# A change to a kernel

A Trainium2 kernel in Tile for eight cores. Each change is traced through the code before it is run; then its result is given, and at the end why.

## The inputs

From the reference program:

~~~python
kernel_name = 'mk_prb_d1_jaxref_r4_d80e76'
~~~

The reference program's inputs, by name, type and shape, before any split over the cores:

~~~text
L0_attn_x: bfloat16 [8, 1024, 256]
L0_attn_Wq: bfloat16 [256, 512]
L0_attn_Wk: bfloat16 [256, 512]
L0_attn_Wv: bfloat16 [256, 256]
L0_attn_Wo: bfloat16 [256, 256]
L0_attn_lambda_q1: bfloat16 [16]
L0_attn_lambda_k1: bfloat16 [16]
L0_attn_lambda_q2: bfloat16 [16]
L0_attn_lambda_k2: bfloat16 [16]
L0_attn_gamma: bfloat16 [256]
L0_attn_beta: bfloat16 [256]
L0_ffn_q_node_w: bfloat16 [15, 256]
L0_ffn_q_node_b: bfloat16 [15]
L0_ffn_q_w1: bfloat16 [16, 256, 64]
L0_ffn_q_b1: bfloat16 [16, 64]
L0_ffn_q_w2: bfloat16 [16, 64, 256]
L0_ffn_q_b2: bfloat16 [16, 256]
L0_ffn_k_node_w: bfloat16 [15, 256]
L0_ffn_k_node_b: bfloat16 [15]
L0_ffn_k_w1: bfloat16 [16, 256, 64]
L0_ffn_k_b1: bfloat16 [16, 64]
L0_ffn_k_w2: bfloat16 [16, 64, 256]
L0_ffn_k_b2: bfloat16 [16, 256]
L0_ffn_v_node_w: bfloat16 [15, 256]
L0_ffn_v_node_b: bfloat16 [15]
L0_ffn_v_w1: bfloat16 [16, 256, 64]
L0_ffn_v_b1: bfloat16 [16, 64]
L0_ffn_v_w2: bfloat16 [16, 64, 256]
L0_ffn_v_b2: bfloat16 [16, 256]
~~~

## The kernel

This version passes the check below.

~~~python
import math
import concourse.bass as bass
from concourse import mybir
from concourse.masks import make_identity
_SH = (("core_a", "core_b", "hbm"), None, None)
def input_shard_spec():
    return {"L0_attn_x": _SH}
BF = mybir.dt.bfloat16
F32 = mybir.dt.float32
OP = mybir.AluOpType
AF = mybir.ActivationFunctionType
AX = mybir.AxisListType
P = 128
BIG = float(2.0**100)
LAMBDA_INIT = 0.8 - 0.6 * math.exp(-0.3 * 11)
ATTN_SCALE = 0.25
SAFE = 68.0
CYCLE_PE_NS = 1390.0
def kernel(tc, ins, outs):
    nc = tc.nc
    from contextlib import ExitStack
    with ExitStack() as ctx:
        _body(ctx, tc, nc, ins, outs[0])
def _body(ctx, tc, nc, ins, out):
    V, S, G, T = nc.vector, nc.scalar, nc.gpsimd, nc.tensor
    const = ctx.enter_context(tc.sbuf_pool(name="const", bufs=1))
    hp = ctx.enter_context(tc.sbuf_pool(name="hid", bufs=1))
    wk = ctx.enter_context(tc.sbuf_pool(name="work", bufs=2))
    pp = ctx.enter_context(tc.sbuf_pool(name="probs", bufs=10))
    psS = ctx.enter_context(tc.psum_pool(name="psS", bufs=3))
    psF = ctx.enter_context(tc.psum_pool(name="psF", bufs=2))
    def A(k):
        t = ins["L0_" + k]
        return t[tuple(slice(None) for _ in t.shape)]
    xr = const.tile([P, 8, 256], BF, name="xr")
    xv = A("attn_x")[0].rearrange("(p t) d -> p t d", t=8)
    wq = hp.tile([P, 2, 512], BF, name="wq", offset=40960)
    wkk = hp.tile([P, 2, 512], BF, name="wkk", offset=43008)
    nc.sync.dma_start(out=xr[:, 0:4, :], in_=xv[:, 0:4, :])
    nc.scalar.dma_start(out=xr[:, 4:8, :], in_=xv[:, 4:8, :])
    nc.sync.dma_start(out=wq[:], in_=A("attn_Wq").rearrange("(ko p) m -> p ko m", p=P))
    nc.scalar.dma_start(out=wkk[:], in_=A("attn_Wk").rearrange("(ko p) m -> p ko m", p=P))
    ident = const.tile([P, P], BF, name="ident")
    make_identity(nc, ident[:])
    wv = const.tile([P, 2, 256], BF, name="wv")
    wo = const.tile([P, 2, 256], BF, name="wo")
    nc.sync.dma_start(out=wv[:], in_=A("attn_Wv").rearrange("(ko p) m -> p ko m", p=P))
    nodes = const.tile([45, 256], BF, name="nodes")
    nbB = const.tile([P, 45], BF, name="nbB")
    lamv = const.tile([P, 4, 16], BF, name="lamv")
    for f, p in enumerate("kvq"):
        nc.sync.dma_start(out=nodes[15 * f : 15 * f + 15, :], in_=A(f"ffn_{p}_node_w"))
        nc.sync.dma_start(out=nbB[:, 15 * f : 15 * f + 15], in_=A(f"ffn_{p}_node_b").partition_broadcast(P))
    for n, k in enumerate(("lambda_q1", "lambda_k1", "lambda_q2", "lambda_k2")):
        nc.sync.dma_start(out=lamv[:, n, :], in_=A("attn_" + k).partition_broadcast(P))
    w1, w2, b2x, lx = {}, {}, {}, {}
    for f, p in enumerate("kvq"):
        w1[f] = const.tile([P, 2, 16, 64], BF, name=f"w1{p}")
        b2x[f] = const.tile([96, 256], BF, name=f"b2x{p}")
        lx[f] = const.tile([96, 1024], BF, name=f"lx{p}")
        for ko in range(2):
            nc.sync.dma_start(
                out=w1[f][:, ko, :, :],
                in_=A(f"ffn_{p}_w1")[:, ko * P : (ko + 1) * P, :].rearrange("l p h -> p l h"),
            )
        if f == 1:
            w2[f] = const.tile([P, 8, 256], BF, name=f"w2{p}")
            nc.sync.dma_start(
                out=w2[f][:], in_=A(f"ffn_{p}_w2").rearrange("l h d -> (l h) d").rearrange("(m p) d -> p m d", p=P)
            )
    gam = const.tile([P, 256], BF, name="gam")
    bet = const.tile([P, 256], BF, name="bet")
    nc.sync.dma_start(out=wo[:], in_=A("attn_Wo").rearrange("(ko p) m -> p ko m", p=P))
    nc.sync.dma_start(out=gam[:], in_=A("attn_gamma").partition_broadcast(P))
    nc.sync.dma_start(out=bet[:], in_=A("attn_beta").partition_broadcast(P))
    ones = const.tile([P, P], BF, name="ones")
    G.memset(ones[:], 1.0)
    mhalf = const.tile([P, 8], F32, name="mhalf")
    G.memset(mhalf[:], -0.5)
    I32 = mybir.dt.int32
    evn = const.tile([P, 2], F32, name="evn")
    id4 = ident[:].rearrange("p (j c) -> p j c", c=32)
    for s in range(2):
        V.tensor_reduce(out=evn[:, s : s + 1], in_=id4[:, :, 16 * s : 16 * s + 16], axis=AX.XY, op=OP.add)
    def rsqrt(out_, var, n, tag):
        v = wk.tile([P, n], F32, name=f"rv{tag}")
        V.tensor_scalar(out=v[:], in0=var, scalar1=1e-5, scalar2=None, op0=OP.add)
        G.tensor_tensor(out=out_, in0=v[:], in1=mhalf[:, 0:n], op=OP.pow)
        return v
    st = const.tile([P, 8, 6], F32, name="st")
    mv = const.tile([P, 8, 2], F32, name="mv")
    rstd = const.tile([P, 8], F32, name="rstd")
    zz = const.tile([P, 3, 8], F32, name="zz")
    std, negm = zz[:, 0, :], zz[:, 1, :]
    nmr = const.tile([P, 8], F32, name="nmr")
    xn = hp.tile([P, 8, 256], BF, name="xn", offset=32768)
    xT = const.tile([P, 2, 1024], BF, name="xT")
    xnT = const.tile([P, 2, 1024], BF, name="xnT")
    epsv = {}
    def ln_stats(h, ts_):
        for t in ts_:
            V.bn_stats(out=st[:, t, :], in_=xr[:, t, :])
        for t in range(4 * h, 4 * h + 4):
            V.bn_aggr(out=mv[:, t, :], in_=st[:, t, :])
        t4 = slice(4 * h, 4 * h + 4)
        epsv[h] = rsqrt(rstd[:, t4], mv[:, t4, 1], 4, "a")
    def ln_apply(h):
        t4 = slice(4 * h, 4 * h + 4)
        if h == 0:
            V.scalar_tensor_tensor(out=nmr[:, t4], in0=mv[:, t4, 0], scalar=-1.0, in1=rstd[:, t4], op0=OP.mult, op1=OP.mult)
        for t in range(4 * h, 4 * h + 4):
            if t % 2 == 0 and h == 0:
                S.activation(out=xn[:, t, :], in_=xr[:, t, :], func=AF.Identity, scale=rstd[:, t : t + 1], bias=nmr[:, t : t + 1])
            else:
                V.tensor_scalar(
                    out=xn[:, t, :], in0=xr[:, t, :], scalar1=mv[:, t, 0:1], scalar2=rstd[:, t : t + 1],
                    op0=OP.subtract, op1=OP.mult,
                )
    def ln_std(h):
        t4 = slice(4 * h, 4 * h + 4)
        V.tensor_tensor(out=std[:, t4], in0=epsv[h][:], in1=rstd[:, t4], op=OP.mult)
    def warm(n):
        ps = psF.tile([P, 512], F32, name="F")
        for _ in range(n):
            T.matmul(ps[:], ident[:], xr[:, 0:2, :].rearrange("p a b -> p (a b)"), start=True, stop=True)
    def tr_half(src, dst, h):
        ps = psF.tile([P, 2, 512], BF, name="F")
        for t in range(4):
            for ko in range(2):
                T.transpose(ps[:, ko, t * P : (t + 1) * P], src[:, 4 * h + t, ko * P : (ko + 1) * P], ident[:])
        V.tensor_copy(out=dst[:, :, h * 512 : (h + 1) * 512], in_=ps[:])
    QT = [const.tile([P, 4, 1024], BF, name=f"QT{s}") for s in range(2)]
    KT = const.tile([P, 4, 1024], BF, name="KT")
    Vx = const.tile([P, 8, 16, 17], BF, name="Vx")
    qm = const.tile([P, 4, 2], F32, name="qm")
    km = const.tile([P, 4], F32, name="km")
    def proj_mm(w, i, h):
        ps = psF.tile([P, 512], F32, name="F")
        for ko in range(2):
            T.matmul(ps[:], w[:, ko, i * P : (i + 1) * P], xnT[:, ko, h * 512 : (h + 1) * 512], start=ko == 0, stop=ko == 1)
        return ps
    def proj_k(i, h, eng=None):
        ps = proj_mm(wkk, i, h)
        dst = KT[:, i, h * 512 : (h + 1) * 512]
        if eng is S:
            S.activation(out=dst, in_=ps[:], func=AF.Copy)
        else:
            V.tensor_copy(out=dst, in_=ps[:])
    def proj_q0(h):
        ps = proj_mm(wq, 0, h)
        sl = slice(h * 512, (h + 1) * 512)
        V.tensor_scalar(out=QT[0][:, 0, sl], in0=ps[:], scalar1=evn[:, 0:1], scalar2=None, op0=OP.mult)
        if h == 0:
            ln_apply(1)
        V.tensor_scalar(out=QT[1][:, 0, sl], in0=ps[:], scalar1=evn[:, 1:2], scalar2=None, op0=OP.mult)
    def proj_q(i, h):
        ps = proj_mm(wq, i, h)
        sl = slice(h * 512, (h + 1) * 512)
        qu = wk.tile([P, 512], BF, name="qu")
        V.tensor_copy(out=qu[:], in_=ps[:])
        for s in range(2):
            G.tensor_scalar(out=QT[s][:, i, sl], in0=qu[:], scalar1=evn[:, s : s + 1], scalar2=1.0, op0=OP.mult, op1=OP.mult)
    bad = const.tile([P, 1], F32, name="bad")
    badi = const.tile([P, 1], I32, name="badi")
    attn_fb = const.tile([P, 8, 256], BF, name="attn_fb")
    grp = const.tile([P, 8], F32, name="grp")
    def score_bound():
        V.tensor_reduce(out=grp[:], in_=ident[:].rearrange("p (g c) -> p g c", c=16), axis=AX.X, op=OP.add)
        for i in range(4):
            for s in range(2):
                V.tensor_reduce(out=qm[:, i, s : s + 1], in_=QT[s][:, i, :], axis=AX.X, op=OP.max, apply_absolute_value=True)
                yield 50
        for i in range(4):
            V.tensor_reduce(out=km[:, i : i + 1], in_=KT[:, i, :], axis=AX.X, op=OP.max, apply_absolute_value=True)
            yield 50
        qx = wk.tile([P, 4], F32, name="qx", bufs=1)
        V.tensor_tensor(out=qx[:], in0=qm[:, :, 0], in1=qm[:, :, 1], op=OP.max)
        V.tensor_tensor(out=qx[:], in0=qx[:], in1=km[:], op=OP.mult)
        px = wk.tile([P, 4, 8], BF, name="px", bufs=1)
        V.tensor_tensor(
            out=px[:], in0=qx[:].unsqueeze(2).to_broadcast([P, 4, 8]), in1=grp[:].unsqueeze(1).to_broadcast([P, 4, 8]), op=OP.mult
        )
        yield 200
        ps = psF.tile([P, 512], F32, name="F")
        T.matmul(ps[:, 0:32], ones[:], px[:].rearrange("p a b -> p (a b)"), start=True, stop=True)
        V.tensor_reduce(out=bad[:], in_=ps[:, 0:32], axis=AX.X, op=OP.max)
        V.tensor_scalar(out=bad[:], in0=bad[:], scalar1=SAFE / ATTN_SCALE, scalar2=None, op0=OP.is_gt)
        V.tensor_copy(out=badi[:], in_=bad[:])
        yield 50
    bound = score_bound()
    def fallback():
        flag = nc.values_load(badi[0:1, 0:1], min_val=0, max_val=1)
        with tc.If(flag > 0):
            with tc.For_i(0, 8, hint_engines=()) as t, tc.For_i(0, 4, hint_engines=()) as i, tc.For_i(0, 4, hint_engines=()) as j:
                for s in range(2):
                    qh = wk.tile([P, P], BF, name="qh")
                    V.tensor_tensor(
                        out=qh[:], in0=QT[s][:, bass.ds(i, 1), bass.ds(t * P, P)].rearrange("p a b -> p (a b)"),
                        in1=grp[:, bass.ds(j * 2 + s, 1)].to_broadcast([P, P]), op=OP.mult,
                    )
                    m2 = wk.tile([P, 2], F32, name="fm2")
                    s2 = wk.tile([P, 2], F32, name="fs2")
                    nm = wk.tile([P, 1], F32, name="nm")
                    pf = wk.tile([P, 1024], BF, name="pf")
                    ssum = wk.tile([P, 1], F32, name="ssum")
                    for done in range(2):
                        for h in range(2):
                            sl = slice(h * 512, (h + 1) * 512)
                            ps = psF.tile([P, 512], F32, name="F")
                            T.matmul(ps[:], qh[:], KT[:, bass.ds(i, 1), sl].rearrange("p a b -> p (a b)"), start=True, stop=True)
                            if not done:
                                V.tensor_reduce(out=m2[:, h : h + 1], in_=ps[:], axis=AX.X, op=OP.max)
                            else:
                                S.activation(out=pf[:, sl], in_=ps[:], func=AF.Exp, bias=nm[:], scale=ATTN_SCALE, accum_out=s2[:, h : h + 1])
                        if not done:
                            V.tensor_tensor(out=nm[:], in0=m2[:, 0:1], in1=m2[:, 1:2], op=OP.max)
                            V.tensor_scalar(out=nm[:], in0=nm[:], scalar1=-ATTN_SCALE, scalar2=None, op0=OP.mult)
                    V.tensor_tensor(out=ssum[:], in0=s2[:, 0:1], in1=s2[:, 1:2], op=OP.add)
                    V.reciprocal(out=ssum[:], in_=ssum[:])
                    if s == 1:
                        V.tensor_tensor(out=ssum[:], in0=ssum[:], in1=lam[:], op=OP.mult)
                    pt = psF.tile([P, 8, P], BF, name="F")
                    for kt in range(8):
                        T.transpose(pt[:, kt, :], pf[:, kt * P : (kt + 1) * P], ident[:])
                    ptS = wk.tile([P, 8, P], BF, name="ptS")
                    V.tensor_copy(out=ptS[:], in_=pt[:])
                    po = psF.tile([P, 512], F32, name="F")
                    for kt in range(8):
                        T.matmul(
                            po[:, 0:16], ptS[:, kt, :], Vx[:, kt, bass.ds(i * 4 + j, 1), 0:16].rearrange("p a b -> p (a b)"),
                            start=kt == 0, stop=kt == 7,
                        )
                    of = wk.tile([P, 16], F32, name=f"of{s}")
                    V.tensor_scalar(out=of[:], in0=po[:, 0:16], scalar1=ssum[:], scalar2=None, op0=OP.mult)
                    if s == 0:
                        of0 = of
                V.tensor_tensor(
                    out=attn_fb[:, bass.ds(t, 1), bass.ds(i * 64 + j * 16, 16)],
                    in0=of0[:].unsqueeze(1), in1=of[:].unsqueeze(1), op=OP.subtract,
                )
    def guard(t0, n, c0, c1):
        V.copy_predicated(
            out=attn[:, t0 : t0 + n, c0:c1], mask=badi[:].unsqueeze(2).to_broadcast([P, n, c1 - c0]), data=attn_fb[:, t0 : t0 + n, c0:c1]
        )
    lam = const.tile([P, 1], F32, name="lam")
    ones3 = const.tile([P, 3, 96], BF, name="ones3")
    RB = const.tile([96, P], BF, name="RB")
    def small_consts():
        id3 = ident[0:96, 0:96].rearrange("p (f c) -> p f c", c=32)
        rbm = wk.tile([96, 1], F32, name="rbm", bufs=1)
        V.tensor_reduce(out=rbm[:], in_=id3[:, 0, 18:25:3], axis=AX.X, op=OP.add)
        V.tensor_scalar(out=RB[:], in0=ones[0:96, :], scalar1=rbm[:], scalar2=None, op0=OP.mult)
        lp = wk.tile([P, 2, 16], F32, name="lp", bufs=1)
        ls = wk.tile([P, 2], F32, name="ls", bufs=1)
        le = wk.tile([P, 2], F32, name="le", bufs=1)
        lv = lamv[:].rearrange("p (a b) d -> p a b d", b=2)
        V.tensor_tensor(out=lp[:], in0=lv[:, :, 0, :], in1=lv[:, :, 1, :], op=OP.mult)
        V.tensor_reduce(out=ls[:], in_=lp[:], axis=AX.X, op=OP.add)
        S.activation(out=le[:], in_=ls[:], func=AF.Exp)
        V.tensor_tensor(out=lam[:], in0=le[:, 0:1], in1=le[:, 1:2], op=OP.subtract)
        V.tensor_scalar(out=lam[:], in0=lam[:], scalar1=LAMBDA_INIT, scalar2=None, op0=OP.add)
    def proj_v(kt2):
        ps = psF.tile([P, 2, 256], F32, name="F")
        for a in range(2):
            kt = 2 * kt2 + a
            for ko in range(2):
                T.matmul(ps[:, a, :], xnT[:, ko, kt * P : (kt + 1) * P], wv[:, ko, :], start=(a == 0 and ko == 0), stop=ko == 1, skip_group_check=True)
        V.tensor_copy(
            out=Vx[:, 2 * kt2 : 2 * kt2 + 2, :, 0:16], in_=ps[:].rearrange("p a (h d) -> p a h d", d=16)
        )
        yield 550
    nwT = const.tile([P, 2, 45], BF, name="nwT")
    cN = const.tile([P, 45], F32, name="cN")
    E = hp.tile([P, 24, 32], BF, name="E", offset=16384)
    E2 = hp.tile([P, 24, 32], BF, name="E2", offset=18432)
    ET = const.tile([96, 1024], BF, name="ET")
    E2T = const.tile([96, 1024], BF, name="E2T")
    rb = const.tile([P, 1024], F32, name="rb")
    pz = const.tile([P, 3, 3, 8], BF, name="pz")
    tf = const.tile([P, 3, 8], F32, name="tf")
    def prep_ffn():
        V.tensor_scalar(out=negm, in0=mv[:, :, 0], scalar1=-1.0, scalar2=None, op0=OP.mult)
        V.tensor_copy(out=zz[:, 2, :], in_=rstd[:])
        V.tensor_copy(out=pz[:, 0], in_=zz[:])
        V.tensor_tensor(out=tf[:], in0=zz[:], in1=pz[:, 0], op=OP.subtract)
        V.tensor_copy(out=pz[:, 1], in_=tf[:])
        V.tensor_tensor(out=tf[:], in0=tf[:], in1=pz[:, 1], op=OP.subtract)
        V.tensor_copy(out=pz[:, 2], in_=tf[:])
        ps = psF.tile([P, 2, 512], BF, name="F")
        for ko in range(2):
            T.transpose(ps[:, ko, 0:45], nodes[:, ko * P : (ko + 1) * P], ident[0:45, 0:45])
        V.tensor_copy(out=nwT[:], in_=ps[:, :, 0:45])
        yield 200, 1
        ps = psF.tile([P, 512], F32, name="F")
        for t in range(8):
            for ko in range(2):
                T.matmul(ps[:, t * 45 : (t + 1) * 45], xT[:, ko, t * P : (t + 1) * P], nwT[:, ko, :], start=(t == 0 and ko == 0), stop=ko == 1, skip_group_check=True)
        for ko in range(2):
            T.matmul(ps[:, 400:445], ones[:], nwT[:, ko, :], start=False, stop=ko == 1, skip_group_check=True)
        V.tensor_copy(out=cN[:], in_=ps[:, 400:445])
        raw = hp.tile([P, 8, 45], F32, name="raw", offset=20480)
        V.tensor_copy(out=raw[:], in_=ps[:, 0:360].rearrange("p (t n) -> p t n", n=45))
        yield 800, 1
        s1 = hp.tile([P, 8, 45], F32, name="s1", offset=0)
        s2 = hp.tile([P, 8, 45], F32, name="s2", offset=2048)
        b8 = lambda a: a.unsqueeze(1).to_broadcast([P, 8, 45])
        b45 = lambda a: a.unsqueeze(2).to_broadcast([P, 8, 45])
        V.tensor_tensor(out=s1[:], in0=b8(nbB[:]), in1=b45(std), op=OP.mult)
        V.tensor_tensor(out=s2[:], in0=b8(cN[:]), in1=b45(negm), op=OP.mult)
        V.tensor_tensor(out=s1[:], in0=s1[:], in1=s2[:], op=OP.add)
        V.tensor_tensor(out=s2[:], in0=raw[:], in1=s1[:], op=OP.add)
        bits = hp.tile([P, 24, 15], F32, name="bits", offset=4096)
        V.tensor_scalar(
            out=bits[:], in0=s2[:].rearrange("p t (f n) -> p (t f) n", n=15), scalar1=0.0, scalar2=None, op0=OP.is_ge
        )
        yield 100, 1
        prev = None
        for lv_ in range(4):
            if lv_ == 3:
                yield 100, 1
            n = 1 << lv_
            cur = hp.tile([P, 24, n, 2], F32, name=f"pl{lv_}", offset=6144 + 2048 * lv_)
            bl = bits[:, :, n - 1 : 2 * n - 1]
            if prev is None:
                V.tensor_copy(out=cur[:, :, :, 1], in_=bl)
                V.tensor_scalar(out=cur[:, :, :, 0], in0=bl, scalar1=-1.0, scalar2=1.0, op0=OP.mult, op1=OP.add)
            else:
                pv = prev[:].rearrange("p g a b -> p g (a b)")
                V.tensor_tensor(out=cur[:, :, :, 1], in0=pv, in1=bl, op=OP.mult)
                V.tensor_tensor(out=cur[:, :, :, 0], in0=pv, in1=cur[:, :, :, 1], op=OP.subtract)
            prev = cur
        sel = prev[:].rearrange("p g a b -> p g (a b)")
        yield 100, 1
        V.tensor_scalar(out=E[:, :, 0:16], in0=sel, scalar1=-1.0, scalar2=None, op0=OP.add)
        E4 = E[:].rearrange("p (t f) c -> p t f c", f=3)
        V.tensor_copy(
            out=E4[:, :, :, 16:25], in_=pz[:].rearrange("p k v t -> p t (k v)").unsqueeze(2).to_broadcast([P, 8, 3, 9])
        )
        V.tensor_copy(out=E4[:, :, :, 25], in_=pz[:, 0, 1, :].unsqueeze(2).to_broadcast([P, 8, 3]))
        sel4 = sel.rearrange("p (t f) l -> p t f l", f=3)
        E24 = E2[:].rearrange("p (t f) c -> p t f c", f=3)
        for r in range(2):
            G.tensor_tensor(
                out=E24[:, :, :, 16 * r : 16 * r + 16], in0=sel4,
                in1=pz[:, r, 0, :].unsqueeze(2).unsqueeze(3).to_broadcast([P, 8, 3, 16]), op=OP.mult,
            )
        yield 100, 2
        for src, dst in ((E, ET), (E2, E2T)):
            ps = psF.tile([P, 1024], BF, name="F")
            for t in range(8):
                T.transpose(ps[0:96, t * P : (t + 1) * P], src[:, 3 * t : 3 * t + 3, :].rearrange("p f c -> p (f c)"), ident[:])
            V.tensor_copy(out=dst[:], in_=ps[0:96, :])
            yield 550, 1
        for h in range(2):
            ps = psF.tile([P, 512], F32, name="F")
            T.matmul(ps[:], RB[:], ET[:, h * 512 : (h + 1) * 512], start=True, stop=True)
            V.tensor_copy(out=rb[:, h * 512 : (h + 1) * 512], in_=ps[:])
            yield 300
    span = [False]
    chs = hp.tile([96, 1024], BF, name="chs", offset=36864)
    cls_ = hp.tile([96, 1024], BF, name="cls", offset=38912)
    def prep_lx():
        for f, p in enumerate("kvq"):
            for r in range(2):
                nc.sync.dma_start(
                    out=lx[f][32 * f + 16 + 3 * r : 32 * f + 17 + 3 * r, :],
                    in_=A(f"ffn_{p}_b1").rearrange("l h -> (l h)").unsqueeze(0),
                )
            G.tensor_scalar(
                out=lx[f][32 * f : 32 * f + 16, :].rearrange("p (l c) -> p l c", c=64),
                in0=ident[32 * f : 32 * f + 16, 32 * f : 32 * f + 16].unsqueeze(2).to_broadcast([16, 16, 64]),
                scalar1=BIG, scalar2=1.0, op0=OP.mult, op1=OP.mult,
            )
        for h in range(2):
            ps = psF.tile([P, 512], F32, name="F")
            sl = slice(h * 512, (h + 1) * 512)
            for f in range(3):
                for ko in range(2):
                    T.matmul(
                        ps[0:96, :], ones3[:, f, :], w1[f][:, ko, 8 * h : 8 * h + 8, :].rearrange("p l h -> p (l h)"),
                        start=f == 0 and ko == 0, stop=f == 2 and ko == 1,
                    )
                if f == 1:
                    span[0] = True
                    yield 1150, 1
            V.tensor_copy(out=chs[:, sl], in_=ps[0:96, :])
            V.tensor_tensor(out=cls_[:, sl], in0=ps[0:96, :], in1=chs[:, sl], op=OP.subtract)
            span[0] = False
            yield 600, 1
        for f in range(3):
            for row, src in ((17, chs), (20, chs), (25, cls_)):
                nc.sync.dma_start(out=lx[f][32 * f + row : 32 * f + row + 1, :], in_=src[32 * f : 32 * f + 1, :])
        yield 50
    FR = mybir.dt.float32r
    hid, hv = [], []
    def alloc_hidden(f):
        if f == 1:
            hv.extend(hp.tile([P, 1024], BF, name=f"hv{m}", offset=2048 * m) for m in range(8))
        else:
            hid[:] = [hp.tile([P, 1024], FR, name=f"hid{f}{m}", offset=4096 * m) for m in range(8)]
    w2f = {}
    def w2_wide(f):
        w2f[f] = const.tile([P, 8, 256], FR, name="w2f")
        G.dma_start(
            out=w2f[f][:], in_=A("ffn_%s_w2" % "kvq"[f]).rearrange("l h d -> (l h) d").rearrange("(m p) d -> p m d", p=P)
        )
    def ffn_hidden(f):
        alloc_hidden(f)
        for m in range(8):
            if f == 2 and m == 3:
                w2_wide(2)
            for h in range(2):
                sl = slice(h * 512, (h + 1) * 512)
                ps = psF.tile([P, 512], F32, name="F")
                for ko in range(2):
                    T.matmul(
                        ps[:], w1[f][:, ko, 2 * m : 2 * m + 2, :].rearrange("p l h -> p (l h)"), xT[:, ko, sl],
                        start=ko == 0, stop=False,
                    )
                T.matmul(ps[:], lx[f][:, m * P : (m + 1) * P], ET[:, sl], start=False, stop=True)
                dst = hv[m] if f == 1 else hid[m]
                V.tensor_scalar(out=dst[:, sl], in0=ps[:], scalar1=0.0, scalar2=None, op0=OP.max)
                yield 820
    qkf = {f: [const.tile([P, 1024], FR, name=f"qk{f}{d}") for d in range(2)] for f in (0, 2)}
    def ffn_out_t(f):
        for d in range(2):
            for h in range(2):
                sl = slice(h * 512, (h + 1) * 512)
                ps = psF.tile([P, 512], F32, name="F")
                span[0] = True
                T.matmul(ps[:], b2x[f][:, d * P : (d + 1) * P], E2T[:, sl], start=True, stop=False)
                for m in range(8):
                    T.matmul(ps[:], w2f[f][:, m, d * P : (d + 1) * P], hid[m][:, sl], start=False, stop=m == 7)
                    if m in (1, 4):
                        yield 800
                if f == 0:
                    V.scalar_tensor_tensor(out=qkf[f][d][:, sl], in0=ps[:], scalar=1.0 / 16.0, in1=rb[:, sl], op0=OP.mult, op1=OP.mult)
                else:
                    V.tensor_copy(out=qkf[f][d][:, sl], in_=ps[:])
                span[0] = False
                yield 800
    vvb = []
    def ffn_out_v(f):
        vvb.append(hp.tile([P, 8, 256], BF, name="vv", offset=40960))
        vv = vvb[0]
        for kt in range(8):
            ps = psF.tile([P, 512], F32, name="F")
            ts_ = slice(kt * P, (kt + 1) * P)
            T.matmul(ps[:, 0:256], E2T[:, ts_], b2x[f][:], start=True, stop=False)
            for m in range(8):
                T.matmul(ps[:, 0:256], hv[m][:, ts_], w2[f][:, m, :], start=False, stop=m == 7)
            V.tensor_scalar(out=vv[:, kt, :], in0=ps[:, 0:256], scalar1=rstd[:, kt : kt + 1], scalar2=None, op0=OP.mult)
            yield 1050
    xb = const.tile([P, 8, 256], F32, name="xb")
    fa = {}
    def fa_scores(t, h):
        ts_ = slice(t * P, (t + 1) * P)
        sl = slice(h * 512, (h + 1) * 512)
        if h == 0:
            fa[t] = {"sc": hp.tile([P, 1024], F32, name=f"sc{t}", offset=16384 + 4096 * (t % 2)), "mx": wk.tile([P, 2], F32, name="mx")}
        ps = psF.tile([P, 512], F32, name="F")
        for d in range(2):
            T.matmul(ps[:], qkf[2][d][:, ts_], qkf[0][d][:, sl], start=d == 0, stop=d == 1)
        V.tensor_scalar(
            out=fa[t]["sc"][:, sl], in0=ps[:], scalar1=1.0, scalar2=None, op0=OP.mult, op1=OP.max, accum_out=fa[t]["mx"][:, h : h + 1]
        )
        if h == 1:
            nm = wk.tile([P, 1], F32, name="nm")
            V.tensor_tensor(out=nm[:], in0=fa[t]["mx"][:, 0:1], in1=fa[t]["mx"][:, 1:2], op=OP.max)
            V.scalar_tensor_tensor(out=nm[:], in0=nm[:], scalar=-1.0, in1=rstd[:, t : t + 1], op0=OP.mult, op1=OP.mult)
            pf = fa[t]["pf"] = wk.tile([P, 1024], BF, name="pf")
            ssum = fa[t]["ssum"] = wk.tile([P, 1], F32, name="fsum", bufs=4)
            S.activation(out=pf[:], in_=fa[t]["sc"][:], func=AF.Exp, bias=nm[:], scale=rstd[:, t : t + 1], accum_out=ssum[:])
        yield 560
    def fa_pt(t):
        pt = psF.tile([P, 8, P], BF, name="F")
        for kt in range(8):
            T.transpose(pt[:, kt, :], fa[t]["pf"][:, kt * P : (kt + 1) * P], ident[:])
        fa[t]["ptS"] = wk.tile([P, 8, P], BF, name="ptS")
        V.tensor_copy(out=fa[t]["ptS"][:], in_=pt[:])
        V.reciprocal(out=fa[t]["ssum"][:], in_=fa[t]["ssum"][:])
        return 550
    def fa_pv(t):
        po = psF.tile([P, 512], F32, name="F")
        for kt in range(8):
            T.matmul(po[:, 0:256], fa[t]["ptS"][:, kt, :], vvb[0][:, kt, :], start=kt == 0, stop=kt == 7)
        V.scalar_tensor_tensor(out=xb[:, t, :], in0=po[:, 0:256], scalar=fa[t]["ssum"][:], in1=xb[:, t, :], op0=OP.mult, op1=OP.add)
        ffn_done[0] = t + 1
        return 1080
    attn = hp.tile([P, 8, 256], BF, name="attn", offset=32768)
    keep = {}
    def qk(u, k0):
        q0, w, i, s = u
        g = 512 // w
        tiles = []
        pss = [psS.tile([P, 2, 512], F32, name="S") for _ in range(2)]
        for a in range(g):
            kt = k0 + a
            for j in range(4):
                r = slice(32 * j, 32 * j + 32)
                T.matmul(
                    pss[j // 2][:, j % 2, a * w : (a + 1) * w], KT[r, i, kt * P : (kt + 1) * P], QT[s][r, i, q0 : q0 + w],
                    start=True, stop=True,
                )
        for jp in range(2):
            pt = pp.tile([P, 2, 512], BF, name="P")
            S.activation(out=pt[:], in_=pss[jp][:], func=AF.Exp, scale=ATTN_SCALE)
            tiles.append(pt)
        return tiles
    def av_piece(u, k0, tiles, first, last):
        q0, w, i, s = u
        nq = w // P
        g = 512 // w
        if first:
            keep["ps"] = psF.tile([P, nq, 4, 17], F32, name="F")
        ps = keep["ps"]
        for a in range(g):
            for j in range(4):
                for qt in range(nq):
                    T.matmul(
                        ps[:, qt, j, :], tiles[j // 2][:, j % 2, a * w + qt * P : a * w + (qt + 1) * P], Vx[:, k0 + a, 4 * i + j, :],
                        start=first and a == 0 and j == 0 and qt == 0, stop=last and a == g - 1, skip_group_check=True,
                    )
        if not last:
            return
        ktend = k0 + g
        src = ps[:]
        if w == 512:
            if ktend == 4:
                keep["part"] = wk.tile([P, 4, 4, 17], F32, name="part")
                V.tensor_copy(out=keep["part"][:], in_=ps[:])
                return
            tot = wk.tile([P, 4, 4, 17], F32, name="tot", bufs=1)
            V.tensor_tensor(out=tot[:], in0=ps[:], in1=keep["part"][:], op=OP.add)
            src = tot[:]
        r = wk.tile([P, nq, 4], F32, name="rcp")
        V.reciprocal(out=r[:], in_=src[:, :, :, 16])
        if s == 1:
            V.tensor_scalar(out=r[:], in0=r[:], scalar1=lam[:], scalar2=None, op0=OP.mult)
        o = wk.tile([P, nq, 4, 16], F32, name=f"o{s}")
        V.tensor_tensor(out=o[:], in0=src[:, :, :, 0:16], in1=r[:].unsqueeze(3).to_broadcast([P, nq, 4, 16]), op=OP.mult)
        if s == 0:
            keep["o0"] = o
        else:
            t0 = q0 // P
            V.tensor_tensor(
                out=attn[:, t0 : t0 + nq, 64 * i : 64 * i + 64].rearrange("p t (h d) -> p t h d", d=16),
                in0=keep["o0"][:], in1=o[:], op=OP.subtract,
            )
            if q0 > 0:
                guard(t0, nq, 64 * i, 64 * i + 64)
    yt = {}
    def final(q0, w):
        t0, n = q0 // P, w // P
        y = yt[q0] = hp.tile([P, n, 256], BF, name=f"y{q0}", offset=36864 + 2 * 256 * t0)
        if q0 == 0:
            guard(0, n, 0, 256)
            yield 50, 1
        aT = wk.tile([P, 2, n, P], BF, name="aT", bufs=1)
        ps = psF.tile([P, 2, n, P], BF, name="F")
        for q in range(n):
            for ko in range(2):
                T.transpose(ps[:, ko, q, :], attn[:, t0 + q, ko * P : (ko + 1) * P], ident[:])
        V.tensor_copy(out=aT[:], in_=ps[:])
        yield 130 * n, 1
        prev = None
        def close(a, yn, l2):
            V.scalar_tensor_tensor(out=y[:, a, :], in0=yn[:], scalar=l2[:], in1=xb[:, t0 + a, :], op0=OP.mult, op1=OP.add)
        for a in range(n):
            ps = psF.tile([P, 256], F32, name="F")
            for ko in range(2):
                T.matmul(ps[:], aT[:, ko, a, :], wo[:, ko, :], start=ko == 0, stop=ko == 1)
            s2 = wk.tile([P, 6], F32, name="st2")
            m2 = wk.tile([P, 2], F32, name="mv2")
            yn = wk.tile([P, 256], F32, name="yn")
            l2 = wk.tile([P, 1], F32, name="l2")
            V.bn_stats(out=s2[:], in_=ps[:])
            V.bn_aggr(out=m2[:], in_=s2[:])
            rsqrt(l2[:], m2[:, 1:2], 1, "b")
            V.scalar_tensor_tensor(out=yn[:], in0=ps[:], scalar=m2[:, 0:1], in1=gam[:], op0=OP.subtract, op1=OP.mult)
            if prev:
                close(*prev)
            prev = (a, yn, l2)
            yield 240, 1
        close(*prev)
        yield 50, 1
    def send(q0, w):
        t0, n = q0 // P, w // P
        ev = hp.tile([P, 8, n * 256], BF, name=f"ev{q0}", offset=2048 * (t0 * 2 if t0 == 0 else {4: 0, 6: 4, 7: 6}[t0]))
        with tc.collective(replica_groups=[list(range(8))], shared_outs=[ev[:]], sems=1) as cc:
            (recv,) = cc.sems
            cc.remote_dma_broadcast_einops(
                ev[:], yt[q0][:].rearrange("p t d -> p (t d)"), remote_sem=recv, repeat="R p f -> S p R f"
            )
            cc.wait_inc(recv, 16, acquire=[ev[:]])
        ov = out[:, :, :].rearrange("r (p t) d -> p r t d", t=8)[:, :, t0 : t0 + n, :]
        last = t0 + n == 8
        for r in range(0, 8, 4):
            for t in range(n):
                eng = nc.scalar if last and r else nc.sync
                eng.dma_start(
                    out=ov[:, r : r + 4, t, :], in_=ev[:, r : r + 4, t * 256 : (t + 1) * 256]
                )
    def run(g):
        for _ in g:
            pass
    def pool_init():
        G.memset(Vx[:, :, :, 16:17], 1.0)
        G.memset(E[:], 0.0)
        G.memset(ones3[:], 0.0)
        for f in range(3):
            G.memset(ones3[:, f, 32 * f : 32 * f + 32], 1.0)
        for f, p in enumerate("kvq"):
            G.memset(lx[f][:], 0.0)
            G.memset(b2x[f][:], 0.0)
            for r in range(2):
                nc.sync.dma_start(out=b2x[f][32 * f + 16 * r : 32 * f + 16 * r + 16, :], in_=A(f"ffn_{p}_b2"))
        G.memset(attn_fb[:], 0.0)
    with tc.manual_schedule(engines={mybir.EngineType.PE, mybir.EngineType.DVE, mybir.EngineType.Pool}):
        ln_stats(0, [0, 1, 2, 3])
        V.bn_stats(out=st[:, 4, :], in_=xr[:, 4, :])
        V.bn_stats(out=st[:, 5, :], in_=xr[:, 5, :])
        ln_apply(0)
        warm(10)
        tr_half(xn, xnT, 0)
        ln_stats(1, [6, 7])
        warm(3)
        proj_k(0, 0, S)
        proj_q0(0)
        pool_init()
        chunks = [(0, 512), (512, 256), (768, 128), (896, 128)]
        ffn_done = [0]
        def background():
            tr_half(xn, xnT, 1)
            yield 550
            yield from proj_v(0)
            proj_k(0, 1)
            yield 600
            for k in range(1, 4):
                yield from proj_v(k)
            small_consts()
            for h in range(2):
                ln_std(h)
            yield 100, 1
            for h in range(2):
                tr_half(xr, xT, h)
                yield 550, 1
            for t in range(8):
                G.tensor_tensor(out=xb[:, t, :], in0=xr[:, t, :], in1=bet[:], op=OP.add)
            yield from prep_ffn()
            w2_wide(0)
            while not lx_ready:
                yield 0, 1
            yield from ffn_hidden(0)
            yield from ffn_out_t(0)
            yield from ffn_hidden(2)
            yield from ffn_out_t(2)
            yield from ffn_hidden(1)
            yield from ffn_out_v(1)
            for t in range(10):
                if t < 8:
                    yield from fa_scores(t, 0)
                if t >= 2:
                    yield fa_pv(t - 2)
                if t < 8:
                    yield from fa_scores(t, 1)
                if 1 <= t <= 8:
                    yield fa_pt(t - 1), int(t > 6)
        due = [0]
        lx_ready = []
        def projections():
            for due[0], key, i, h in (
                (14, 1, 1, 0), (14, 0, 1, 0), (18, 1, 1, 1), (30, None, 0, 0), (30, 1, 2, 0), (30, 0, 2, 0), (34, 1, 2, 1), (43, 1, 3, 0),
                (44, 0, 3, 0), (46, 1, 3, 1), (47, 0, 0, 1), (48, 0, 1, 1), (50, 0, 2, 1), (51, 0, 3, 1),
            ):
                if key is None:
                    yield from prep_lx()
                    lx_ready.append(True)
                elif key:
                    proj_k(i, h)
                elif i == 0:
                    proj_q0(h)
                else:
                    proj_q(i, h)
                yield 600, 1
            due[0] = 52
            for _ in bound:
                yield 50, 1
            yield 0, 1
            checked.append(True)
        def finish(ch):
            yield from final(*ch)
            send(*ch)
        work = []
        for q0, w in chunks:
            for i in range(4):
                for s in range(2):
                    for k0 in range(0, 8, 512 // w):
                        work.append(((q0, w, i, s), k0))
        streams = {"main": [background(), 1], "proj": [projections(), 7]}
        credit = 0.0
        spent = [0.0]
        bursts = []
        group = []
        after = []
        checked = []
        def pick(c):
            order = ["final", "main", "proj"]
            if due[0] - 3 <= c:
                order = ["final", "proj", "main"]
            for name in order:
                if name in streams and streams[name][1] <= c:
                    return name
            return None
        def step(c):
            if checked and not span[0]:
                checked.clear()
                fallback()
                return 0
            name = pick(c)
            if name is None:
                return None
            d = next(streams[name][0], None)
            if d is None:
                del streams[name]
                return 0
            if isinstance(d, tuple):
                streams[name][1] = c + d[1]
                d = d[0]
            spent[0] += d
            return d
        marks = []
        for c, (u, k0) in enumerate(work):
            q0, w, i, s = u
            tiles = qk(u, k0)
            credit += CYCLE_PE_NS
            burst = bursts[0] if bursts and bursts[0][0] <= c else None
            if burst:
                bursts.pop(0)
                for n, (uu, kk, tt) in enumerate(burst[1]):
                    av_piece(uu, kk, tt, n == 0, n == len(burst[1]) - 1)
                    credit -= 420
                uu, kk, _ = burst[1][-1]
                if uu[2] == 3 and uu[3] == 1 and kk + 512 // uu[1] == 8:
                    after.append((uu[0], uu[1], c + 1))
            if credit > 0 and not (burst and len(burst[1]) > 2):
                if after and after[0][2] <= c and after[0][0] + after[0][1] <= ffn_done[0] * P:
                    if "final" not in streams:
                        streams["final"] = [finish(after.pop(0)[:2]), c]
                while credit > 0:
                    d = step(c)
                    if d is None:
                        credit = min(credit, 700.0)
                        break
                    credit -= d
            marks.append((c, int(spent[0]), ffn_done[0]))
            group.append((u, k0, tiles))
            g = 512 // w
            if k0 + g == 8 or (w == 512 and k0 == 3):
                bursts.append((c + 2, group))
                group = []
        print("bg marks", marks[::8], "total", spent[0], "left", {k: sum(1 for _ in v[0]) for k, v in streams.items()})
        for _, group in bursts:
            for n, (uu, kk, tt) in enumerate(group):
                av_piece(uu, kk, tt, n == 0, n == len(group) - 1)
        after.append(chunks[-1])
        for ch in after:
            run(finish(ch[:2]))
~~~

## The check

Each version is built for the chip and then run in the instruction-level simulator with its race detector on. The run must end, and the outputs must be finite and agree with the reference within bounds. A version can fail by a data race, a semaphore race, a deadlock, NaN or inf, wrong values, a read of memory that it has not written, or a refusal by the build. The simulator fills memory that was never written with NaN and refuses most reads of bytes that still belong to an earlier tile. Tile gives a tile its slot at its first write; tiles of one tag take their slots in the order in which the code first writes them, while other ready work may be reordered; a deadlock over slots is found when the kernel is built.

## Change 1, to the kernel above

~~~diff
--- before.py
+++ after.py
@@ -96,20 +96,23 @@
     xn = hp.tile([P, 8, 256], BF, name="xn", offset=32768)
     xT = const.tile([P, 2, 1024], BF, name="xT")
     xnT = const.tile([P, 2, 1024], BF, name="xnT")
-    epsv = {}
-    def ln_stats(h, ts_):
-        for t in ts_:
-            V.bn_stats(out=st[:, t, :], in_=xr[:, t, :])
-        for t in range(4 * h, 4 * h + 4):
-            V.bn_aggr(out=mv[:, t, :], in_=st[:, t, :])
-        t4 = slice(4 * h, 4 * h + 4)
-        epsv[h] = rsqrt(rstd[:, t4], mv[:, t4, 1], 4, "a")
+    epsv = const.tile([P, 8], F32, name="epsv")
+    def ln_stats(h, pairs):
+        for p0, raw in pairs:
+            if raw:
+                for t in (p0, p0 + 1):
+                    V.bn_stats(out=st[:, t, :], in_=xr[:, t, :])
+            for t in (p0, p0 + 1):
+                V.bn_aggr(out=mv[:, t, :], in_=st[:, t, :])
+            t2 = slice(p0, p0 + 2)
+            V.tensor_scalar(out=epsv[:, t2], in0=mv[:, t2, 1], scalar1=1e-5, scalar2=None, op0=OP.add)
+            G.tensor_tensor(out=rstd[:, t2], in0=epsv[:, t2], in1=mhalf[:, 0:2], op=OP.pow)
     def ln_apply(h):
         t4 = slice(4 * h, 4 * h + 4)
-        if h == 0:
-            V.scalar_tensor_tensor(out=nmr[:, t4], in0=mv[:, t4, 0], scalar=-1.0, in1=rstd[:, t4], op0=OP.mult, op1=OP.mult)
         for t in range(4 * h, 4 * h + 4):
             if t % 2 == 0 and h == 0:
+                t2 = slice(t, t + 2)
+                V.scalar_tensor_tensor(out=nmr[:, t2], in0=mv[:, t2, 0], scalar=-1.0, in1=rstd[:, t2], op0=OP.mult, op1=OP.mult)
                 S.activation(out=xn[:, t, :], in_=xr[:, t, :], func=AF.Identity, scale=rstd[:, t : t + 1], bias=nmr[:, t : t + 1])
             else:
                 V.tensor_scalar(
@@ -118,7 +121,7 @@
                 )
     def ln_std(h):
         t4 = slice(4 * h, 4 * h + 4)
-        V.tensor_tensor(out=std[:, t4], in0=epsv[h][:], in1=rstd[:, t4], op=OP.mult)
+        V.tensor_tensor(out=std[:, t4], in0=epsv[:, t4], in1=rstd[:, t4], op=OP.mult)
     def warm(n):
         ps = psF.tile([P, 512], F32, name="F")
         for _ in range(n):
@@ -484,9 +487,11 @@
         po = psF.tile([P, 512], F32, name="F")
         for kt in range(8):
             T.matmul(po[:, 0:256], fa[t]["ptS"][:, kt, :], vvb[0][:, kt, :], start=kt == 0, stop=kt == 7)
+            if kt == 3:
+                yield 520
         V.scalar_tensor_tensor(out=xb[:, t, :], in0=po[:, 0:256], scalar=fa[t]["ssum"][:], in1=xb[:, t, :], op0=OP.mult, op1=OP.add)
         ffn_done[0] = t + 1
-        return 1080
+        yield 520
     attn = hp.tile([P, 8, 256], BF, name="attn", offset=32768)
     keep = {}
     def qk(u, k0):
@@ -617,14 +622,14 @@
                 nc.sync.dma_start(out=b2x[f][32 * f + 16 * r : 32 * f + 16 * r + 16, :], in_=A(f"ffn_{p}_b2"))
         G.memset(attn_fb[:], 0.0)
     with tc.manual_schedule(engines={mybir.EngineType.PE, mybir.EngineType.DVE, mybir.EngineType.Pool}):
-        ln_stats(0, [0, 1, 2, 3])
-        V.bn_stats(out=st[:, 4, :], in_=xr[:, 4, :])
-        V.bn_stats(out=st[:, 5, :], in_=xr[:, 5, :])
+        ln_stats(0, [(0, True), (2, True)])
         ln_apply(0)
-        warm(10)
+        warm(8)
         tr_half(xn, xnT, 0)
-        ln_stats(1, [6, 7])
-        warm(3)
+        for t in range(4, 8):
+            V.bn_stats(out=st[:, t, :], in_=xr[:, t, :])
+        ln_stats(1, [(4, False), (6, False)])
+        warm(2)
         proj_k(0, 0, S)
         proj_q0(0)
         pool_init()
@@ -661,7 +666,7 @@
                 if t < 8:
                     yield from fa_scores(t, 0)
                 if t >= 2:
-                    yield fa_pv(t - 2)
+                    yield from fa_pv(t - 2)
                 if t < 8:
                     yield from fa_scores(t, 1)
                 if 1 <= t <= 8:
@@ -670,8 +675,8 @@
         lx_ready = []
         def projections():
             for due[0], key, i, h in (
-                (14, 1, 1, 0), (14, 0, 1, 0), (18, 1, 1, 1), (30, None, 0, 0), (30, 1, 2, 0), (30, 0, 2, 0), (34, 1, 2, 1), (43, 1, 3, 0),
-                (44, 0, 3, 0), (46, 1, 3, 1), (47, 0, 0, 1), (48, 0, 1, 1), (50, 0, 2, 1), (51, 0, 3, 1),
+                (14, 1, 1, 0), (14, 0, 1, 0), (18, 1, 1, 1), (24, None, 0, 0), (26, 1, 2, 0), (27, 0, 2, 0), (28, 1, 2, 1), (30, 1, 3, 0),
+                (31, 0, 3, 0), (32, 1, 3, 1), (33, 0, 0, 1), (34, 0, 1, 1), (35, 0, 2, 1), (36, 0, 3, 1),
             ):
                 if key is None:
                     yield from prep_lx()
@@ -683,9 +688,9 @@
                 else:
                     proj_q(i, h)
                 yield 600, 1
-            due[0] = 52
+            due[0] = 0
             for _ in bound:
-                yield 50, 1
+                yield 50, 2
             yield 0, 1
             checked.append(True)
         def finish(ch):
~~~

### Trace

1. The hunks in order.
 - LN: `epsv` becomes a const tile [P, 8]; `ln_stats` works in column pairs of `st`, `mv`, `epsv`, `rstd`; `nmr` is written per pair inside `ln_apply`.
 - `ln_std` reads `epsv[:, t4]`.
 - `fa_pv` becomes a generator that yields after kt == 3 with its psF tile `po` open.
 - Startup: `warm(8)`, `warm(2)`; the four second-half `bn_stats` now follow `tr_half(xn, xnT, 0)`.
 - The caller uses `yield from fa_pv(t - 2)`.
 - The due numbers of `projections` are pulled in.
 - `due[0]` becomes 0 for the bound, whose steps yield `50, 2`.

2. LN columns. `ln_stats(0, [(0, True), (2, True)])`: p0 = 0 writes `st` 0,1, `mv` 0,1, `epsv[:, 0:2]`, then Pool writes `rstd[:, 0:2]`; p0 = 2 covers 2,3. For h = 1 the explicit loop writes `st` 4..7 first, then pairs (4, False) and (6, False) aggregate. All eight columns are filled. `mhalf[:, 0:2]` was memset earlier. The Pool operands are SBUF F32, and Tile supplies the DVE-to-Pool waits.

3. Could `nmr` be read unwritten? For h = 0, t = 0 writes `nmr[:, 0:2]` and reads column 0; t = 2 writes 2:4 and reads column 2. For h = 1 the else branch uses `mv` and `rstd` only. `ln_std` reads all of `epsv` in the background, after both `ln_stats` calls. The old `rva` buffers go and 32 bytes of const arrive, so space is flat.

4. Could the new DVE order make a cycle? DVE: pair stats, `nmr` and odd tiles waiting for Pool's pow; ACT does tiles 0 and 2; PE transposes xn; DVE copies into xnT; then `bn_stats` 4..7. Pool's pow for the second half waits only on DVE. `ln_apply(1)` sits in `proj_q0(0)`, after `ln_stats(1, ...)`. Every arrow points forward. `warm` fills a psF tile that nobody reads; fewer matmuls change no data.

5. `fa_pv` holding `po`. psF has two slots. Question: can two openings overlap and starve a third? While `po` is open, the main stream is suspended inside `fa_pv`. Bursts take one F tile and evacuate it before returning. `final` takes `ps` for aT and then one per a, each read by DVE before its yield. So at most `po` plus one live tile at any instant, and that tile's readers precede the next allocation. `po`'s remaining matmuls need only `ptS` and `vv`, already written. PSUM accumulation: no other group shares `po`'s bank, since two live tiles sit in different banks. The Trainium skill's PSUM page says a start matmul clears bits only in its own bank and quadrants, so interleaved groups leave the partial sum alone.

6. `ffn_done[0] = t + 1` is set after the evacuation is issued, so `final` cannot read `xb` ahead of it. The sole caller was converted, so no generator object is added to `spent`.

7. `fallback` takes psF tiles in a control-flow block and is held off only by `span`, which `fa_pv` does not set. Can it land between the halves? That needs the cycle of `checked`. Pick priority uses the due of the previous item, because the generator sets the new one on resuming. Bursts of four occur at c = 5, 9, 13, ... (c mod 4 = 1) and skip all steps there. With main costs up to 820, debt before a burst is above -820, then 1390 - 1680 gives above -1110, and the next +1390 is positive, so the other three cycles run.

8. Projections: item 1 at 7, item 2 at 8, item 3 at 10, prep_lx's first part at 11, its later parts at 12, 14, 15 and 16, since `pick` takes proj whenever main is not ready. Items then fall at 22, 23, 24, 26, 27, 28, 30, 31, 32, 34. Work reaches i = 2 at c = 32 and i = 3 at 48, and needs the h = 1 queries at 64. KT/QT for i = 2 arrive at 22, 23, 24, for i = 3 at 26, 27, 28, and the second query halves by 34. All precede their readers.

9. Does the slower bound leave `badi` unwritten at the first `guard`? `score_bound` has 8 + 4 + 1 + 1 = 14 yields; `badi` is written on the 14th resume. Starting near c = 40 at the latest and stepping on even cycles, that is 40 + 26 = 66. The first guard needs q0 > 0 and s = 1: work 68..71, burst at 73. Chunk 0's guard comes no sooner than c = 66 and waits also for `ffn_done` of 4. The margin is about six cycles, and the loss of a cycle or two after a 1150 cost in prep_lx fits in it. `due[0] = 0` keeps proj ahead of main, so no other stream takes its turns.

10. `checked` follows by about 70. Main's cost before `fa_scores`: about 7650 + 2 × (13120 + 9600) + 13120 + 8400 = 74600. Supply by c = 70 is about 70 × 970 = 68000, less some 12000 of projections, so main is near 56000, around `ffn_hidden(1)`, well before any `fa_pv`. If `span` is still set, the fallback waits for that tile to close. `attn_fb` was memset, so a guard before the fallback reads defined bytes, and an unset flag copies nothing.

11. prep_lx's open tile (11 to 12, then 14 to 15): main is then in `prep_ffn`, with no tile held over a yield, so one slot stays free. `chs` at 36864 starts where xn ends (32768 + 4096) and precedes the `y` tiles. The earlier last reads of `wq` and `wkk` only help `vv` at 40960.

12. Weighing. No missing writer, no illegal operand, no third live psF tile. The riskiest access is the guard's read of `badi` at burst 73, closed by the count that puts its write at about 66 at the latest; next is `po` held open, closed by every other F tile being evacuated before its yield. The cycle counts are estimates, which leaves some doubt. The forecast is a pass.

Verdict before the run: it passes the check (chance of passing: 79 in 100).

### Result

The version passed the check.

## Why change 1 passed

A near version read memory that it had not written, or went out of bounds:

~~~text
concourse.bass_interp.WorkerFailure: Worker process crashed during simulation: 1 (exit code 1), 2 (exit code 1), 3 (exit code 1), 4 (exit code 1), 5 (exit code 1), 6 (exit code 1), 7 (exit code 1), 8 (exit code 1)
Worker 1 raised RuntimeError: Attempt to read data for sbuf tensor badi_185 (id: 46) accessed memory that's uninitialized
(The other workers' errors are in this exception's `raised`, and on stderr.)
~~~

From that version to this one:

~~~diff
--- before.py
+++ after.py
@@ -676,6 +676,6 @@
         def projections():
             for due[0], key, i, h in (
-                (14, 1, 1, 0), (14, 0, 1, 0), (18, 1, 1, 1), (30, None, 0, 0), (30, 1, 2, 0), (30, 0, 2, 0), (34, 1, 2, 1), (43, 1, 3, 0),
-                (44, 0, 3, 0), (46, 1, 3, 1), (47, 0, 0, 1), (48, 0, 1, 1), (50, 0, 2, 1), (51, 0, 3, 1),
+                (14, 1, 1, 0), (14, 0, 1, 0), (18, 1, 1, 1), (24, None, 0, 0), (26, 1, 2, 0), (27, 0, 2, 0), (28, 1, 2, 1), (30, 1, 3, 0),
+                (31, 0, 3, 0), (32, 1, 3, 1), (33, 0, 0, 1), (34, 0, 1, 1), (35, 0, 2, 1), (36, 0, 3, 1),
             ):
                 if key is None:
~~~

The fragile place is `badi`. Only the last part of `score_bound` writes it, in `V.tensor_copy(out=badi[:], in_=bad[:])`, while `guard` passes it as the mask of `V.copy_predicated`. The first guard with `q0 > 0` is issued when the burst holding the s = 1 unit of chunk (512, 256) is evacuated: work 68 to 71, burst at c = 73. Emission order decides: a guard emitted before the copy reads memory that nothing has written.

The bound is the tail of `projections()`, so it starts only when all fourteen listed items are done, and this change makes each of its steps cost two cycles with `yield 50, 2`. Fourteen resumes then span 26 cycles. The pulled-in list, ending at `(36, 0, 3, 1)`, lets the items finish early enough for the copy to come before c = 73.

The near version differs only in that list. Its last item sets `due[0]` to 51, so the bound gains priority over `main` only from c = 48, and 48 + 26 = 74 is past 73. Its message, an uninitialized read of `badi_185`, agrees; it names no reading instruction, but the code leaves only a guard: the other reader, `fallback`, is emitted after `checked`, which follows the copy. The original kernel kept the late list but stepped the bound with `yield 50, 1`, which shortens the tail to about 17 cycles, since a cycle with a burst of four runs no step. The rule comes from the code and the message.

On a chip. No chip run of this version is shown, and a pass in the simulator leaves that open.

The trace in hindsight. The forecast was right. Step 9 decided it: it found the 14 yields, the write on the last resume and the first guard at c = 73, which is the near version's fault. Its "c = 66" rests on the estimated start near c = 40 and was not run; the pass shows only that the write came before the guard.

Step 9's "no other stream takes its turns" is too wide as a reason, since `pick` tries "final" before "proj"; but "final" cannot enter `streams` before c = 66 and waits for `ffn_done`, so the count stands.

Step 12 is false in "every other F tile being evacuated before its yield": `prep_lx` and `ffn_out_t` yield with their `ps` open. Both have ended before `fa_pv` runs, so step 5's bound of two live tiles holds.

Step 10's totals for `main` are estimates. The result settles the doubt about `badi`, and shows that holding `po` across a yield caused no deadlock or wrong sum in this run.

To carry over. When a generator's steps are spaced out or its queue reordered, recount the cycle at which its last step writes a flag against the cycle of the flag's first reader, since here only emission order puts the write first.
